# A change to a kernel

A Trainium2 kernel in raw Bass. Each change is traced through the code before it is run; then its result is given, and at the end why.

## The inputs

From the reference program:

~~~python
kernel_name = 'mk_sandwich_d4_jaxref_r8_18dee2'
~~~

The reference program's inputs, by name, type and shape:

~~~text
L0_attn_x: float32 [8, 256, 128]
L0_attn_qkv_w: float32 [128, 384]
L0_attn_qkv_b: float32 [384]
L0_attn_out_w: float32 [128, 128]
L0_attn_out_b: float32 [128]
L0_ffn_sg: float32 [352, 128]
L0_ffn_su: float32 [352, 128]
L0_ffn_sd: float32 [128, 352]
L0_ffn_rg: float32 [7, 352, 128]
L0_ffn_ru: float32 [7, 352, 128]
L0_ffn_rd: float32 [7, 128, 352]
L0_ffn_wr: float32 [7, 128]
L0_ffn_rb: float32 [7]
L1_attn_w_qkv: float32 [128, 384]
L1_attn_w_out: float32 [128, 128]
L1_attn_b_out: float32 [128]
L1_ffn_Wp1: float32 [128, 128]
L1_ffn_bp1: float32 [128]
L1_ffn_Wp2: float32 [128, 8]
L1_ffn_bp2: float32 [8]
L1_ffn_W1: float32 [8, 128, 256]
L1_ffn_b1: float32 [8, 256]
L1_ffn_W2: float32 [8, 256, 128]
L1_ffn_b2: float32 [8, 128]
L1_ffn_Wo: float32 [128, 128]
L1_ffn_bo: float32 [128]
L2_attn_Wq: float32 [128, 1024]
L2_attn_Wk: float32 [128, 256]
L2_attn_Wv: float32 [128, 256]
L2_attn_Wpost: float32 [1024, 128]
L2_ffn_Wp1: float32 [128, 128]
L2_ffn_bp1: float32 [128]
L2_ffn_Wp2: float32 [128, 8]
L2_ffn_bp2: float32 [8]
L2_ffn_W1: float32 [8, 128, 256]
L2_ffn_b1: float32 [8, 256]
L2_ffn_W2: float32 [8, 256, 128]
L2_ffn_b2: float32 [8, 128]
L2_ffn_Wo: float32 [128, 128]
L2_ffn_bo: float32 [128]
L3_attn_Wq: float32 [128, 128]
L3_attn_Wk: float32 [128, 128]
L3_attn_Wv: float32 [128, 128]
L3_attn_Wo: float32 [128, 128]
L3_ffn_centroid: float32 [8, 128]
L3_ffn_Wg: float32 [8, 128, 342]
L3_ffn_bg: float32 [8, 342]
L3_ffn_W1: float32 [8, 128, 342]
L3_ffn_b1: float32 [8, 342]
L3_ffn_W2: float32 [8, 342, 128]
L3_ffn_b2: float32 [8, 128]
~~~

## The kernel

This version passes the check below. Parts that the changes do not touch are left out, as marked.

~~~python
from contextlib import ExitStack
import numpy as np
import concourse.bass as bass
from concourse import mybir
F32 = mybir.dt.float32
F32R = mybir.dt.float32r
U32 = mybir.dt.uint32
BF16 = mybir.dt.bfloat16
ALU = mybir.AluOpType
ACT = mybir.ActivationFunctionType
AX = mybir.AxisListType.X
P = 128
SEQS = 8
SEQ = 256
T = SEQ // P
TILES = SEQS * T
NH = 16
NG = 4
HG = NH // NG
EPS = 1e-5
MASKED = -1e30
BANK = 512
D8 = 8
D64 = 64
# ... lines 25 to 32 left out
class Signal:
    def __init__(self, sem, per):
        self.sem, self.per = sem, per
    def credit(self, eng):
        eng.sem_inc(self.sem, DEPTH * self.per)
    def at(self, i, c, back=0):
        assert 1 <= c <= self.per and 0 <= back <= DEPTH
        return i * self.per + ((DEPTH - back) * self.per + c)
def own_wait(eng, sem):
    eng.sem_inc(sem, 1)
class Chain:
    def __init__(self, sem, per):
        self.sem, self.sig, self.per, self.n = sem, Signal(sem, per), per, 0
    def begin(self, i):
        self.i, self.n = i, 0
    def next(self):
        self.n += 1
        return self.sem
    def so_far(self):
        return self.sig.at(self.i, self.n)
    def end(self):
        assert self.n == self.per, f"{self.n} signals, not {self.per}"
def merge(*parts):
    parts = list(parts)
    while parts:
        for part in list(parts):
            if next(part, "end") == "end":
                parts.remove(part)
def skip(n):
    for _ in range(n):
        yield
def issue(part):
    for _ in part:
        pass
def pipeline(eng, front, back):
    issue(front(0, 0))
    with eng.Fori(0, (SEQS - 2) // 2) as t:
        merge(back(t * 2, 0), front(t * 2 + 1, 1))
# ... lines 71 to 76 stand in the diff
        self.sems = []
        ctx.callback(self.release)
        self.dve_waited, self.sp_waited = self.sem("dve_waited"), self.sem("sp_waited")
        self.ps = ctx.enter_context(nc.psum_tensor(f"{name}_banks", [P, 8, BANK], F32))
    def sb(self, name, shape, dt=F32):
        return self.ctx.enter_context(self.nc.sbuf_tensor(f"{self.name}_{name}", shape, dt))
    def sem(self, name):
        self.sems.append(self.nc.alloc_semaphore(name=f"{self.name}_{name}"))
        return self.sems[-1]
# ... lines 86 to 88 left out
    def sig(self, name, per):
        return Signal(self.sem(name), per)
class Norm:
# ... lines 92 to 100 left out
    CHAIN = 2
    def moments(self, nc, dve, chain, src):
        for j in range(self.n):
            last = nc.vector.bn_stats(self.stats[:, j, :], src(j))
        last.then_inc(chain.next(), 1)
        dve.wait_ge(chain.sem, chain.so_far())
# ... lines 107 to 109 left out
        last.then_inc(chain.next(), 1)
        dve.wait_ge(chain.sem, chain.so_far())
        nc.vector.tensor_scalar(self.var[:, :], self.mean_var[:, :, 1], EPS, None, ALU.add).then_inc(
# ... lines 113 to 120 left out
def add_normed(nc, dve, chain, norm, i, x, tile0, f):
    dve.wait_ge(norm.rstd_ready.sem, norm.rstd_ready.at(i, 1))
    for j in range(norm.n):
        last = norm.apply(nc, j, f[:, j, :], f[:, j, :])
    last.then_inc(chain.next(), 1)
    dve.wait_ge(chain.sem, chain.so_far())
    for j in range(norm.n):
        last = nc.vector.tensor_tensor(x[:, tile0 + j, :], x[:, tile0 + j, :], f[:, j, :], ALU.add)
    last.then_inc(chain.next(), 1)
def attention8(nc, g, layer, blob):
    causal, rope = layer == 0, layer == 1
    FILLS = 3 if causal else 4
    SCALE = float(D8) ** -0.5
    DV = D8 + 1
    COLS = 32
    x = g.x
    with ExitStack() as ctx:
        st = Stage(nc, ctx, f"a{layer}")
        ps = st.ps
        n_w = blob.shape[1]
        w = st.sb("w", [P, n_w])
        at, off = {}, 0
# ... lines 143 to 161 left out
        V = [st.sb(f"V{k}", [P, T, NH, COLS]) for k in range(2)]
        raw = [st.sb(f"raw{k}", [P, SEQ]) for k in range(2)]
        pick = st.sb("pick", [P, HG * DV])
        rowmax = st.sb("rowmax", [P, T, NH])
        mrow = [[st.sb(f"mrow{k}{j}", [NG, SEQ], F32R) for j in range(NG)] for k in range(2)]
        probs = [st.sb(f"probs{k}", [P, FILLS, BANK]) for k in range(2)]
        recip = st.sb("recip", [P, T, NH])
        cx = st.sb("cx", [P, T, P])
        cxT = st.sb("cxT", [P, SEQ])
# ... lines 171 to 174 left out
        y_ready, yT_ps, yT_ready = st.sig("y_ready", 1), st.sig("yT_ps", 1), st.sig("yT_ready", 1)
        qk_ps, qk_ready = st.sig("qk_ps", 1), st.sig("qk_ready", 1)
        hi_ready, lo_ready = st.sig("hi_ready", 1), st.sig("lo_ready", 1)
        v_ps, v_ready = st.sig("v_ps", 1), st.sig("v_ready", 1)
        stack_ps, stack_ready = st.sig("stack_ps", 4), st.sig("stack_ready", 4)
        score_ps, rowmax_ready = st.sig("score_ps", NG * FILLS), st.sig("rowmax_ready", NG * FILLS)
        max_ps, mrow_ready = st.sig("max_ps", NG), st.sig("mrow_ready", NG)
        mrow_placed = [st.sem(f"mrow_placed{j}") for j in range(NG)]
        sT_ps, exp_done = st.sig("sT_ps", NG * FILLS), st.sig("exp_done", NG * FILLS)
        pv_done, raw_ready, picked = st.sig("pv_done", NG), st.sig("raw_ready", NG), st.sig("picked", NG)
        cx_ready = st.sig("cx_ready", 1)
        cxT_ps, cxT_ready = st.sig("cxT_ps", 1), st.sig("cxT_ready", 1)
        out_ps, f_ready = st.sig("out_ps", 1), st.sig("f_ready", 1)
        front_chain = Chain(st.sem("dve_front"), Norm.CHAIN + (2 if rope else 0))
        back_chain = Chain(st.sem("dve_back"), Norm.CHAIN + 3)
        Q_HI, Q_LO, K_HI, K_LO = (4 * k for k in range(4))
        HEAD = 6
# ... lines 192 to 194 left out
        def _(sp):
# ... lines 196 to 200 left out
            def front(i, p):
                yield from skip(HEAD + FILLS + 2)
                for j in range(NG):
                    sp.wait_ge(mrow_ready.sem, mrow_ready.at(i, j + 1))
                    sp.dma_start(QT[p][32 * j + ROWS:32 * j + ROWS + 1, :, :].bitcast(F32),
                                 mrow[p][j][:, :].bitcast(F32)).then_inc(
                        mrow_placed[j], 16)
                    yield from skip(FILLS)
# ... lines 209 to 213 left out
            def front(i, p):
                norm_in.power(nc, pool, i, g.minus_half)
                yield
            def back(i, p):
                yield from skip(GROUPS + 2)
                norm_out.power(nc, pool, i, g.minus_half)
                yield
# ... lines 221 to 342 left out
            def to_sbuf(i, m):
                act.wait_ge(pv_done.sem, pv_done.at(i, m + 1))
                if m < 2:
                    act.wait_ge(picked.sem, picked.at(i, m + 3, 1))
                else:
                    act.wait_ge(picked.sem, picked.at(i, m - 1))
                nc.scalar.activation(raw[m % 2][:, :], ps[:, 6, 0:SEQ], ACT.Copy).then_inc(raw_ready.sem, 1)
# ... lines 350 to 523 left out
def load_experts(nc, g, layer, src_gu, src_down, w):
    width = F_EXP[layer]
    last_rows = width - (FC - 1) * P
    with ExitStack() as ctx:
        st = Stage(nc, ctx, f"w{layer}")
# ... lines 529 to 543 left out
        def _(sp):
# ... lines 545 to 552 left out
        def _(act):
# ... lines 554 to 561 left out
        def _(dve):
# ... lines 563 to 573 left out
def experts(nc, g, layer, blob, w):
# ... lines 575 to 582 left out
    with ExitStack() as ctx:
        st = Stage(nc, ctx, f"m{layer}")
        ps = st.ps
        wb = st.sb("w", [P, blob.shape[1]])
        at = columns(wb, MOE[layer])
# ... lines 588 to 620 left out
        y_ready, yT_ps, yT_ready = st.sig("y_ready", 1), st.sig("yT_ps", 1), st.sig("yT_ready", 1)
# ... lines 622 to 628 left out
        accT_ready, f_ps, f_ready = st.sig("accT_ready", 1), st.sig("f_ps", 1), st.sig("f_ready", 1)
        front_chain = Chain(st.sem("dve_front"), Norm.CHAIN + (9 if by_distance else 9))
        back_chain = Chain(st.sem("dve_back"), Norm.CHAIN + 2)
        block = ctx.enter_context(nc.Block())
        def run_pipeline(eng, front, back, finish):
            issue(front(0))
            merge(back(0), front(1))
            with eng.Fori(1, RUNS - 1) as t:
# ... lines 637 to 644 stand in the diff
        @block.gpsimd
        def _(pool):
            for s in [norm_in.rstd_ready, norm_out.rstd_ready, gated_done] + ([dist_ready] if by_distance else []):
                s.credit(pool)
            def front(k):
                yield from skip(6)
                norm_in.power(nc, pool, k, g.minus_half)
                yield from skip(8)
                if by_distance:
                    pool.wait_ge(d2_ready.sem, d2_ready.at(k, 1))
                    nc.gpsimd.tensor_tensor(score[:, :, :], score[:, :, :],
                                            g.plus_half[:, 0:RT * NE].rearrange("p (t e) -> p t e", t=RT),
                                            ALU.pow).then_inc(dist_ready.sem, 1)
            def back(i):
                for n in range(N):
# ... lines 660 to 667 left out
                    nc.gpsimd.tensor_tensor(gated[n % 2][0:r, :], gate[n % 2][0:r, :], weights[e % 2][0:r, :],
                                            ALU.mult).then_inc(gated_done.sem, 1)
                    yield
            def finish(i):
                yield from skip(7)
                norm_out.power(nc, pool, i, g.minus_half)
                yield
            run_pipeline(pool, front, back, finish)
        @block.vector
        def _(dve):
# ... lines 678 to 686 left out
            if by_distance:
# ... lines 688 to 692 left out
                nc.vector.tensor_tensor(c2[:, 0:NE], at["router"], at["router"], ALU.mult).then_inc(c2_sq, 1)
                dve.wait_ge(c2_sq, 1)
                nc.vector.tensor_scalar(c2[:, 2 * NE:3 * NE], at["router"], -2.0, None, ALU.mult).then_inc(c2_sq, 1)
# ... lines 696 to 800 left out
            def back(i):
                for n in range(N):
                    if n >= 1:
                        hidden(i, n - 1)
                    if n >= 2:
                        low_part(i, n - 2)
                    yield
# ... lines 808 to 977 left out
            def finish(i):
                for n in range(N - 3, N):
                    down(i, n)
                    yield
                yield
                pe.wait_ge(accT_ready.sem, accT_ready.at(i, 1))
                for t in range(RT):
                    last = nc.tensor.transpose(ps[:, 6, t * P:(t + 1) * P], accT[:, t * P:(t + 1) * P], g.ident[:, :])
                last.then_inc(f_ps.sem, 1)
                yield
# ... lines 988 to 992 left out
    at, off = {}, 0
    for name, width in names:
        at[name] = tensor[:, off:off + width]
# ... lines 996 to 1001 left out
        st = Stage(nc, ctx, f"f{layer}")
        ps = st.ps
        wb = st.sb("w", [P, blob.shape[1]])
        at = columns(wb, SEL)
# ... lines 1006 to 1018 left out
        y_ready, yT_ps, yT_ready = st.sig("y_ready", 1), st.sig("yT_ps", 1), st.sig("yT_ready", 1)
# ... lines 1020 to 1024 left out
        out_ps, f_ready = st.sig("out_ps", 1), st.sig("f_ready", 1)
        front_chain = Chain(st.sem("dve_front"), Norm.CHAIN + 2)
        back_chain = Chain(st.sem("dve_back"), Norm.CHAIN + 3)
# ... lines 1028 to 1031 left out
            def front(i, p):
                yield
                yield
                yield
                sp.wait_ge(chosen_ready.sem, chosen_ready.at(i, 1))
                own_wait(sp, st.sp_waited)
                sp.wait_ge(f_ready.sem, f_ready.at(i, 1, 2))
                own_wait(sp, st.sp_waited)
                e = sp.value_load(chosen[p][0:1, 0:1], min_val=0, max_val=NE - 1)
                sp.dma_start(expert[p][:, :], experts_dram[e, :, :]).then_inc(expert_loaded[p], 16)
                yield
# ... lines 1043 to 1047 left out
            def front(i, p):
                norm_in.power(nc, pool, i, g.minus_half)
                yield
            def back(i, p):
                yield
                yield
                norm_out.power(nc, pool, i, g.minus_half)
                yield
# ... lines 1056 to 1112 left out
            def front(i, p):
                yield
                act.wait_ge(yT_ps.sem, yT_ps.at(i, 1))
                act.wait_ge(h_ps.sem, h_ps.at(i, 2, 2))
                nc.scalar.activation(yT[p][:, :], ps[:, 0, 0:SEQ], ACT.Copy).then_inc(yT_ready.sem, 1)
                yield
                act.wait_ge(nav_ps.sem, nav_ps.at(i, 1))
                nc.scalar.activation(nav[:, :], ps[:, 1, 0:1], ACT.Gelu, bias=at["nav_b"]).then_inc(nav_ready.sem, 1)
                yield
            def back(i, p):
                act.wait_ge(expert_loaded[p], (i - p) * 8 + 16)
                for c in range(2):
                    act.wait_ge(h_ps.sem, h_ps.at(i, c + 1))
                    nc.scalar.activation(hT[:, c, :], ps[:, 2 + c, 0:SEQ], ACT.Gelu, bias=ex[p]["b1"][:, c:c + 1]).then_inc(
                        h_ready.sem, 1)
                yield
                act.wait_ge(r_ps.sem, r_ps.at(i, 1))
                nc.scalar.activation(rT[:, :], ps[:, 4, 0:SEQ], ACT.Identity, bias=ex[p]["b2"]).then_inc(r_ready.sem, 1)
                yield
# ... lines 1132 to 1174 left out
def channel_attention(nc, g, blob):
    SCALE = float(D8) ** -0.5
    x = g.x
    with ExitStack() as ctx:
        st = Stage(nc, ctx, "a3")
        ps = st.ps
        wb = st.sb("w", [P, blob.shape[1]])
        at = columns(wb, MIX)
# ... lines 1183 to 1187 left out
        top, neg_top, total, recip = (st.sb(n, [P, 1]) for n in ("top", "neg_top", "total", "recip"))
        cxT = st.sb("cxT", [P, SEQ])
# ... lines 1190 to 1192 left out
        y_ready, yT_ps, yT_ready = st.sig("y_ready", 1), st.sig("yT_ps", 1), st.sig("yT_ready", 1)
        qk_ps, qk_ready, v_ps, v_ready = (st.sig(n, 1) for n in ("qk_ps", "qk_ready", "v_ps", "v_ready"))
        z_ps, top_ready, exp_ready, zn_ready = (st.sig(n, 1) for n in ("z_ps", "top_ready", "exp_ready", "zn_ready"))
        cxT_ps, cxT_ready, out_ps, f_ready = (st.sig(n, 1) for n in ("cxT_ps", "cxT_ready", "out_ps", "f_ready"))
        front_chain = Chain(st.sem("dve_front"), Norm.CHAIN)
        back_chain = Chain(st.sem("dve_back"), Norm.CHAIN + 5)
        block = ctx.enter_context(nc.Block())
        @block.sync
        def _(sp):
            sp.dma_start(wb[:, :], blob).then_inc(loaded, 16)
        @block.gpsimd
        def _(pool):
            norm_in.rstd_ready.credit(pool)
            norm_out.rstd_ready.credit(pool)
            def front(i, p):
                norm_in.power(nc, pool, i, g.minus_half)
                yield
            def back(i, p):
                yield
                yield
                yield
                norm_out.power(nc, pool, i, g.minus_half)
                yield
            pipeline(pool, front, back)
        @block.vector
        def _(dve):
# ... lines 1219 to 1222 left out
            def front(i, p):
                front_chain.begin(i)
                norm_in.moments(nc, dve, front_chain, lambda j: x[:, i * T + j, :])
                dve.wait_ge(norm_in.rstd_ready.sem, norm_in.rstd_ready.at(i, 1))
                for j in range(T):
                    last = norm_in.apply(nc, j, y[:, j, :], x[:, i * T + j, :])
                last.then_inc(y_ready.sem, 1)
                yield
                front_chain.end()
# ... lines 1232 to 1258 left out
        def _(act):
# ... lines 1260 to 1262 left out
            def front(i, p):
                yield
                act.wait_ge(yT_ps.sem, yT_ps.at(i, 1))
                nc.scalar.activation(yT[:, :], ps[:, 0, 0:SEQ], ACT.Copy).then_inc(yT_ready.sem, 1)
                yield
                act.wait_ge(qk_ps.sem, qk_ps.at(i, 1))
                nc.scalar.activation(qk[p][:, :, :], ps[:, 1, :].rearrange("p (t d) -> p t d", t=T), ACT.Copy).then_inc(
                    qk_ready.sem, 1)
                act.wait_ge(v_ps.sem, v_ps.at(i, 1))
                nc.scalar.activation(vT[p][:, :], ps[:, 0, 0:SEQ], ACT.Copy).then_inc(v_ready.sem, 1)
                yield
            def back(i, p):
                act.wait_ge(top_ready.sem, top_ready.at(i, 1))
                act.wait_ge(zn_ready.sem, zn_ready.at(i, 1, 1))
                nc.scalar.activation(z_exp[:, :], z[:, :], ACT.Exp, bias=neg_top[:, :], scale=SCALE,
                                     accum_out=total[:, :]).then_inc(exp_ready.sem, 1)
                yield
                yield
                act.wait_ge(cxT_ps.sem, cxT_ps.at(i, 1))
                nc.scalar.activation(cxT[:, :], ps[:, 3, 0:SEQ], ACT.Copy).then_inc(cxT_ready.sem, 1)
                yield
            pipeline(act, front, back)
        @block.tensor
        def _(pe):
# ... lines 1287 to 1290 left out
            def front(i, p):
                yield
                pe.wait_ge(y_ready.sem, y_ready.at(i, 1))
                pe.wait_ge(v_ready.sem, v_ready.at(i, 1, 1))
                for t in range(T):
                    last = nc.tensor.transpose(ps[:, 0, t * P:(t + 1) * P], y[:, t, :], g.ident[:, :])
                last.then_inc(yT_ps.sem, 1)
                yield
                pe.wait_ge(yT_ready.sem, yT_ready.at(i, 1))
# ... lines 1300 to 1304 left out
                mm(ps[:, 0, 0:SEQ], at["wv"], yT[:, :], start=True, stop=True).then_inc(v_ps.sem, 1)
                yield
            def back(i, p):
# ... lines 1308 to 1315 left out
                pe.wait_ge(v_ready.sem, v_ready.at(i, 1))
                pe.wait_ge(cxT_ready.sem, cxT_ready.at(i, 1, 1))
                mm(ps[:, 3, 0:SEQ], zn[:, :], vT[p][:, :], start=True, stop=True).then_inc(cxT_ps.sem, 1)
                yield
                pe.wait_ge(cxT_ready.sem, cxT_ready.at(i, 1))
                pe.wait_ge(f_ready.sem, f_ready.at(i, 1, 1))
                for t in range(T):
                    last = mm(ps[:, 4, t * P:(t + 1) * P], cxT[:, t * P:(t + 1) * P], at["wo"], start=True, stop=True)
# ... lines 1324 to 1333 stand in the diff
        st = Stage(nc, ctx, "a2")
        ps = st.ps
        wb = st.sb("w", [P, blob.shape[1]])
        at = columns(wb, GQA)
        y = [st.sb(f"y{k}", [P, T, P]) for k in range(2)]
        f = st.sb("f", [P, T, P])
# ... lines 1340 to 1354 stand in the diff
        y_ready, yT_ps, yT_ready = st.sig("y_ready", 1), st.sig("yT_ps", 1), st.sig("yT_ready", 1)
        q_ps, q_hi_ready, q_lo_ready = st.sig("q_ps", NG), st.sig("q_hi_ready", NG), st.sig("q_lo_ready", NG)
        k_ps, k_hi_ready, k_lo_ready = st.sig("k_ps", 2), st.sig("k_hi_ready", 2), st.sig("k_lo_ready", 2)
        v_ps, v_ready = st.sig("v_ps", 1), st.sig("v_ready", 1)
        FILLS = 4
        score_ps, rowmax_ready = st.sig("score_ps", NG * FILLS), st.sig("rowmax_ready", NG * FILLS)
# ... lines 1361 to 1386 stand in the diff
            norm_out.rstd_ready.credit(pool)
# ... lines 1388 to 1412 stand in the diff
            dve.wait_ge(constants, 3)
            def front(i, p):
# ... lines 1415 to 1421 stand in the diff
                yield
                yield
                for j in range(NG):
                    dve.wait_ge(q_hi_ready.sem, q_hi_ready.at(i, j + 1))
# ... lines 1426 to 1431 left out
                for n in range(2):
                    dve.wait_ge(k_hi_ready.sem, k_hi_ready.at(i, n + 1))
                    bank = ps[:, (n + 1) % 2, :].rearrange("p (g t) -> p g t", g=2)
                    for half, rows in enumerate((slice(0, D64), slice(D64, P))):
                        last = nc.vector.tensor_tensor(K["lo"][p][rows, half, 2 * n:2 * n + 2, :], bank[rows],
                                                       K["hi"][p][rows, half, 2 * n:2 * n + 2, :].bitcast(F32),
# ... lines 1438 to 1447 stand in the diff
                    for n in range(FILLS):
                        c = j * FILLS + n
                        dve.wait_ge(score_ps.sem, score_ps.at(i, c + 1))
# ... lines 1451 to 1492 stand in the diff
                yield
                act.wait_ge(yT_ps.sem, yT_ps.at(i, 1))
                nc.scalar.activation(yT[:, :], ps[:, 0, 0:SEQ], ACT.Copy).then_inc(yT_ready.sem, 1)
                yield
                act.wait_ge(sT_ps.sem, sT_ps.at(i, NG * FILLS, 2))
                for j in range(NG):
                    act.wait_ge(q_ps.sem, q_ps.at(i, j + 1))
                    nc.scalar.activation(Q["hi"][p][:, 2 * j:2 * j + 2, :],
                                         ps[:, (j + 1) % 2, :].rearrange("p (h t) -> p h t", h=2), ACT.Copy).then_inc(
                        q_hi_ready.sem, 1)
                    if j == 1:
                        yield
                for n in range(2):
                    act.wait_ge(k_ps.sem, k_ps.at(i, n + 1))
                    bank = ps[:, (n + 1) % 2, :].rearrange("p (g t) -> p g t", g=2)
# ... lines 1508 to 1552 stand in the diff
            def front(i, p):
                yield
                pe.wait_ge(y_ready.sem, y_ready.at(i, 1))
                pe.wait_ge(mrow_ready.sem, mrow_ready.at(i, NG, 1))
                for t in range(T):
                    last = nc.tensor.transpose(ps[:, 0, t * P:(t + 1) * P], y[p][:, t, :], g.ident[:, :])
                last.then_inc(yT_ps.sem, 1)
                yield
                pe.wait_ge(yT_ready.sem, yT_ready.at(i, 1))
                for j in range(NG):
# ... lines 1563 to 1568 left out
                    last.then_inc(q_ps.sem, 1)
                    if j == 1:
                        yield
                for n in range(2):
                    pe.wait_ge(q_lo_ready.sem, q_lo_ready.at(i, n + 3))
                    for h in range(2):
                        o = 2 * n + h
                        last = mm(ps[:, (n + 1) % 2, h * SEQ:(h + 1) * SEQ], at["wk"][:, o * P:(o + 1) * P], yT[:, :],
                                  start=True, stop=True)
                    last.then_inc(k_ps.sem, 1)
                pe.wait_ge(k_lo_ready.sem, k_lo_ready.at(i, 1))
# ... lines 1580 to 1590 stand in the diff
                            else:
                                pe.wait_ge(rowmax_ready.sem, rowmax_ready.at(i, c - 1))
                            t, pair = n // 2, 2 * j + n % 2
                            for h in range(2):
# ... lines 1595 to 1614 stand in the diff
                    pe.wait_ge(exp_done.sem, exp_done.at(i, NG * FILLS - 1 + c, 1))
                else:
                    pe.wait_ge(exp_done.sem, exp_done.at(i, c - 1))
                t, pair = n // 2, 2 * j + n % 2
                keys = slice(t * P, (t + 1) * P)
                bank = ps[:, 4 + c % 2, :]
                mm(bank, ones_row[:, :], maxima[:, j, (n % 2) * BANK:(n % 2 + 1) * BANK], start=True, stop=False)
                for h in range(2):
                    o = bank[:, h * SEQ:(h + 1) * SEQ]
                    mm(o, K["hi"][p][:, h, j, keys], Q["hi"][p][:, pair, :], start=False, stop=False)
# ... lines 1625 to 1679 stand in the diff
}
class Globals:
    pass
def expert_weights(nc, ctx, layer):
    sb = lambda name, shape: ctx.enter_context(nc.sbuf_tensor(f"e{layer}_{name}", shape, F32R))
    return {f"{k}_{part}": sb(f"{k}_{part}", shape) for part in ("hi", "lo")
            for k, shape in (("gu", [P, NE, 2 * F_EXP[layer]]), ("down", [P, NE, FC, P]))}
def program(nc, a, out_dram, only=None):
    g = Globals()
    with ExitStack() as ctx:
        def sb(name, shape, dt=F32):
            return ctx.enter_context(nc.sbuf_tensor(name, shape, dt))
        g.x = sb("x", [P, TILES, P])
        g.ident = sb("ident", [P, P])
# ... lines 1694 to 1697 left out
        with nc.semaphore("x_loaded") as x_loaded, nc.Block() as block:
            @block.sync
            def _(sp):
                sp.dma_start(g.x[:, :, :], a["x"].rearrange("b (t p) d -> p (b t) d", p=P)).then_inc(x_loaded, 16)
                sp.dma_start(g.ident[:, :], a["ident"]).then_inc(x_loaded, 16)
# ... lines 1703 to 1705 left out
            def _(dve):
# ... lines 1707 to 1731 left out
        with nc.semaphore("x_stored") as x_stored, nc.Block() as block:
            @block.sync
            def _(sp):
                sp.dma_start(out_dram.rearrange("b (t p) d -> p (b t) d", p=P), g.x[:, :, :]).then_inc(x_stored, 16)
                sp.wait_ge(x_stored, 16)
def packed(inputs):
# ... lines 1738 to 1770 left out
    turned = qkv1[:, :2 * P].reshape(P, 2 * NH, 2, D8 // 2)[:, :, ::-1].reshape(P, 2 * P)
    a["att1"] = np.hstack([qkv1[:, :2 * P], turned, qkv1[:, 2 * P:], f32("L1_attn_w_out"), rows(f32("L1_attn_b_out")),
                           cos, sin])
    for k in (1, 2):
        c = lambda n: f32(f"L{k}_ffn_{n}")
        a[f"ffn{k}"] = np.hstack([c("Wp1"), cols(c("bp1")), c("Wp2"), rows(c("bp2")), c("Wo"), rows(c("bo"))])
        w2 = c("W2").reshape(NE, 2, P, P).transpose(0, 2, 1, 3).reshape(NE, P, 2 * P)
        a[f"experts{k}"] = np.concatenate([c("W1"), w2, c("b1").reshape(NE, 2, P).transpose(0, 2, 1),
# ... lines 1779 to 1786 stand in the diff
    iota = rows(np.arange(NE, dtype=np.float32))
    t = lambda k: f32(k).T
    pad = lambda v, n: np.pad(v, [(0, n - v.shape[0])] + [(0, 0)] * (v.ndim - 1))
    gate0, up0, down0 = (np.concatenate([f32(f"L0_ffn_r{c}"), f32(f"L0_ffn_s{c}")[None]]) for c in "gud")
    a["gu0"] = np.concatenate([gate0.transpose(0, 2, 1), up0.transpose(0, 2, 1)], axis=2)
    a["down0"] = down0.transpose(0, 2, 1)
    logit_bias = np.full((NE,), MASKED, np.float32)
# ... lines 1794 to 1816 left out
~~~

## The check

Each version is built for the chip and then run in the instruction-level simulator with its race detector on. The run must end, and the outputs must be finite and agree with the reference within bounds. A version can fail by a data race, a semaphore race, a deadlock, NaN or inf, wrong values, a read of memory that it has not written, or a refusal by the build. The simulator fills memory that was never written with NaN and refuses most reads of bytes that still belong to an earlier tile.

## Change 1, to the kernel above

~~~diff
--- before.py
+++ after.py
@@ -71,6 +71,16 @@
         merge(back(t * 2 + 1, 1), front(t * 2 + 2, 0))
     merge(back(SEQS - 2, 0), front(SEQS - 1, 1))
     issue(back(SEQS - 1, 1))
+def pipeline3(eng, front, back, finish):
+    issue(front(0, 0))
+    merge(back(0, 0), front(1, 1))
+    with eng.Fori(0, (SEQS - 2) // 2) as t:
+        merge(finish(t * 2), back(t * 2 + 1, 1), front(t * 2 + 2, 0))
+        merge(finish(t * 2 + 1), back(t * 2 + 2, 0), front(t * 2 + 3, 1))
+    merge(finish(SEQS - 2), back(SEQS - 1, 1))
+    issue(finish(SEQS - 1))
+def nothing(*_):
+    return iter(())
 class Stage:
     def __init__(self, nc, ctx, name):
         self.nc, self.ctx, self.name = nc, ctx, name
@@ -637,8 +647,6 @@
                 merge(finish(t - 1), back(t), front(t + 1))
             merge(finish(RUNS - 2), back(RUNS - 1))
             issue(finish(RUNS - 1))
-        def nothing(i):
-            return skip(0)
         @block.sync
         def _(sp):
             sp.dma_start(wb[:, :], blob).then_inc(loaded, 16)
@@ -1324,10 +1332,11 @@
                 last.then_inc(out_ps.sem, 1)
                 yield
             pipeline(pe, front, back)
-GQA = [("wq", NH * D64), ("wk", NG * P), ("wv", NG * D64), ("wpost", NH * D64)]
+GQA = [("wq", NH * D64), ("wk", NG * P), ("wv", NG * D64), ("wpost", NH * D64),
+       ("spread_sums", NH // 2 * P)]
 def grouped_attention(nc, g, blob):
     SCALE = float(D64) ** -0.5
-    DV = D64 + 1
+    COLS = 32
     PAIRS = NH // 2
     x = g.x
     with ExitStack() as ctx:
@@ -1340,15 +1349,17 @@
         yT = st.sb("yT", [P, SEQ])
         Q = {part: [st.sb(f"q_{part}{k}", [P, PAIRS, SEQ], F32R) for k in range(2)] for part in ("hi", "lo")}
         K = {part: [st.sb(f"k_{part}{k}", [P, 2, NG, SEQ], F32R) for k in range(2)] for part in ("hi", "lo")}
-        V = [st.sb(f"V{k}", [P, T, NG, DV]) for k in range(2)]
+        V = [st.sb(f"V{k}", [P, T, NG, D64]) for k in range(2)]
+        sum_cols = st.sb("sum_cols", [P, NG, COLS])
         rowmax = st.sb("rowmax", [P, T, NH])
         mrow = [st.sb(f"mrow{k}", [NG, SEQ], F32R) for k in range(NG)]
         maxima = st.sb("maxima", [P, NG, HG * SEQ], F32R)
         ones_row = st.sb("ones_row", [P, P], F32R)
         ones_raw = st.sb("ones_raw", [P, P])
         probs = [st.sb(f"probs{k}", [P, 4, BANK]) for k in range(2)]
-        recip = st.sb("recip", [P, HG])
-        cx = st.sb("cx", [P, T, NH * D64])
+        recip = st.sb("recip", [P, SEQ])
+        skip_y = st.sb("skip_y", [P, T, P])
+        craw = st.sb("craw", [P, PAIRS, SEQ])
         cxT = st.sb("cxT", [P, PAIRS, SEQ])
         norm_in, norm_out = Norm(st, "in", T), Norm(st, "out", T)
         loaded, constants = st.sem("loaded"), st.sem("constants_ready")
@@ -1361,26 +1372,28 @@
         max_ps, mrow_ready = st.sig("max_ps", NG), st.sig("mrow_ready", NG)
         mrow_placed = [st.sem(f"mrow_placed{j}") for j in range(NG)]
         sT_ps, exp_done = st.sig("sT_ps", NG * FILLS), st.sig("exp_done", NG * FILLS)
-        pv_done, cx_ready = st.sig("pv_done", NG * T), st.sig("cx_ready", NG * T)
-        cxT_ps, cxT_ready = st.sig("cxT_ps", NG), st.sig("cxT_ready", NG)
+        pv_done, craw_ready = st.sig("pv_done", NG), st.sig("craw_ready", NG)
+        recip_ready, recip_ps, cxT_ready = st.sig("recip_ready", 1), st.sig("recip_ps", NG), st.sig("cxT_ready", NG)
+        skip_ready = st.sig("skip_ready", 1)
         out_ps, f_ready = st.sig("out_ps", 1), st.sig("f_ready", 1)
         front_chain = Chain(st.sem("dve_front"), Norm.CHAIN)
-        back_chain = Chain(st.sem("dve_back"), Norm.CHAIN + 2 + NG * T)
+        back_chain = Chain(st.sem("dve_back"), Norm.CHAIN + 2)
+        HEAD = 5
+        FINISH = 8
         block = ctx.enter_context(nc.Block())
         @block.sync
         def _(sp):
             sp.dma_start(wb[:, :], blob).then_inc(loaded, 16)
             def front(i, p):
-                for _ in range(5):
-                    yield
+                yield from skip(HEAD + FILLS + 2)
                 for j in range(NG):
                     sp.wait_ge(mrow_ready.sem, mrow_ready.at(i, j + 1))
                     own_wait(sp, st.sp_waited)
                     sp.wait_ge(sT_ps.sem, sT_ps.at(i, (j + 1) * FILLS, 1))
                     sp.dma_start(maxima[0:1, j, :].rearrange("p (h q) -> p h q", h=HG).bitcast(F32),
                                  mrow[j][:, :].bitcast(F32)).then_inc(mrow_placed[j], 16)
-                    yield
-            pipeline(sp, front, lambda i, p: iter(()))
+                    yield from skip(FILLS)
+            pipeline3(sp, front, nothing, nothing)
         @block.gpsimd
         def _(pool):
             norm_in.rstd_ready.credit(pool)
@@ -1388,25 +1401,26 @@
             def front(i, p):
                 norm_in.power(nc, pool, i, g.minus_half)
                 yield
-            def back(i, p):
-                for _ in range(7):
-                    yield
+            def finish(i):
+                yield from skip(7)
                 norm_out.power(nc, pool, i, g.minus_half)
                 yield
-            pipeline(pool, front, back)
+            pipeline3(pool, front, nothing, finish)
         @block.vector
         def _(dve):
             for s in (norm_in.var_ready, norm_out.var_ready, y_ready, q_lo_ready, k_lo_ready, v_ready,
-                      rowmax_ready, cx_ready, f_ready, front_chain.sig, back_chain.sig):
+                      rowmax_ready, recip_ready, cxT_ready, skip_ready, f_ready, front_chain.sig, back_chain.sig):
                 s.credit(dve)
             for k in range(2):
                 for part in ("hi", "lo"):
                     nc.vector.memset(K[part][k][D64:P, 0, :, :].bitcast(F32), 0.0)
                     nc.vector.memset(K[part][k][0:D64, 1, :, :].bitcast(F32), 0.0)
-                nc.vector.memset(V[k][:, :, :, D64:DV], 1.0)
             nc.vector.memset(maxima[:, :, :].bitcast(F32), 0.0)
+            nc.vector.memset(sum_cols[:, :, :], 0.0)
             nc.vector.memset(ones_raw[:, :], 0.0).then_inc(constants, 1)
             dve.wait_ge(constants, 1)
+            for j in range(NG):
+                nc.vector.memset(sum_cols[:, j, :].rearrange("p (c r) -> p c r", r=NG)[:, :, j:j + 1], 1.0)
             nc.vector.memset(ones_raw[0:1, :], 1.0).then_inc(constants, 1)
             dve.wait_ge(constants, 2)
             nc.vector.tensor_copy(ones_row[:, :], ones_raw[:, :]).then_inc(constants, 1)
@@ -1415,7 +1429,7 @@
                 front_chain.begin(i)
                 norm_in.moments(nc, dve, front_chain, lambda j: x[:, i * T + j, :])
                 dve.wait_ge(norm_in.rstd_ready.sem, norm_in.rstd_ready.at(i, 1))
-                dve.wait_ge(f_ready.sem, f_ready.at(i, 1, 2))
+                dve.wait_ge(skip_ready.sem, skip_ready.at(i, 1, 2))
                 for j in range(T):
                     last = norm_in.apply(nc, j, y[p][:, j, :], x[:, i * T + j, :])
                 last.then_inc(y_ready.sem, 1)
@@ -1438,10 +1452,10 @@
                                                        ALU.subtract)
                     last.then_inc(k_lo_ready.sem, 1)
                 dve.wait_ge(v_ps.sem, v_ps.at(i, 1))
-                dve.wait_ge(pv_done.sem, pv_done.at(i, NG * T, 2))
-                nc.vector.tensor_copy(V[p][:, :, :, 0:D64],
+                dve.wait_ge(pv_done.sem, pv_done.at(i, NG, 2))
+                nc.vector.tensor_copy(V[p][:, :, :, :],
                                       ps[:, 1, :].rearrange("p (t g d) -> p t g d", t=T, g=NG)).then_inc(v_ready.sem, 1)
-                yield
+                yield from skip(HEAD - 3)
                 for j in range(NG):
                     if j == 0:
                         dve.wait_ge(max_ps.sem, max_ps.at(i, NG, 1))
@@ -1451,42 +1465,40 @@
                         t, h = n // 2, 4 * j + 2 * (n % 2)
                         nc.vector.reduce_max(rowmax[:, t, h:h + 2], ps[:, 2 + c % 2, :].rearrange("p (h k) -> p h k", h=2),
                                              AX).then_inc(rowmax_ready.sem, 1)
-                    yield
+                        yield
                 front_chain.end()
             def back(i, p):
+                yield from skip(FINISH)
+                dve.wait_ge(y_ready.sem, y_ready.at(i, 1))
+                nc.vector.tensor_copy(skip_y[:, :, :], y[p][:, :, :]).then_inc(skip_ready.sem, 1)
+                yield
+            def finish(i):
                 back_chain.begin(i)
+                dve.wait_ge(pv_done.sem, pv_done.at(i, NG))
+                nc.vector.reciprocal(recip[:, :], ps[:, 7, 0:SEQ]).then_inc(recip_ready.sem, 1)
                 yield
                 for j in range(NG):
-                    for t in range(T):
-                        dve.wait_ge(pv_done.sem, pv_done.at(i, j * T + t + 1))
-                        if t == 0 and j == 0:
-                            dve.wait_ge(cxT_ps.sem, cxT_ps.at(i, NG, 1))
-                        c = ps[:, 6, 0:HG * DV].rearrange("p (h d) -> p h d", h=HG)
-                        nc.vector.reciprocal(recip[:, :], c[:, :, D64]).then_inc(back_chain.next(), 1)
-                        dve.wait_ge(back_chain.sem, back_chain.so_far())
-                        nc.vector.tensor_tensor(
-                            cx[:, t, j * HG * D64:(j + 1) * HG * D64].rearrange("p (h d) -> p h d", h=HG), c[:, :, 0:D64],
-                            recip[:, :].rearrange("p (h o) -> p h o", o=1).to_broadcast([P, HG, D64]),
-                            ALU.mult).then_inc(cx_ready.sem, 1)
-                        dve.wait_ge(cx_ready.sem, cx_ready.at(i, j * T + t + 1))
+                    dve.wait_ge(recip_ps.sem, recip_ps.at(i, j + 1))
+                    dve.wait_ge(craw_ready.sem, craw_ready.at(i, j + 1))
+                    nc.vector.tensor_tensor(cxT[:, 2 * j:2 * j + 2, :], ps[:, 6, :].rearrange("p (h t) -> p h t", h=2),
+                                            craw[:, 2 * j:2 * j + 2, :], ALU.mult).then_inc(cxT_ready.sem, 1)
                     yield
-                yield
-                yield
                 dve.wait_ge(out_ps.sem, out_ps.at(i, 1))
-                nc.vector.tensor_tensor(f[:, :, :], ps[:, 7, 0:SEQ].rearrange("p (t d) -> p t d", t=T), y[p][:, :, :],
-                                        ALU.add).then_inc(f_ready.sem, 1)
+                dve.wait_ge(skip_ready.sem, skip_ready.at(i, 1))
+                nc.vector.tensor_tensor(f[:, :, :], ps[:, 7, SEQ:2 * SEQ].rearrange("p (t d) -> p t d", t=T),
+                                        skip_y[:, :, :], ALU.add).then_inc(f_ready.sem, 1)
+                yield
                 dve.wait_ge(f_ready.sem, f_ready.at(i, 1))
                 norm_out.moments(nc, dve, back_chain, lambda j: f[:, j, :])
-                yield
+                yield from skip(2)
                 add_normed(nc, dve, back_chain, norm_out, i, x, i * T, f)
                 dve.wait_ge(back_chain.sem, back_chain.so_far())
                 back_chain.end()
-                yield
-            pipeline(dve, front, back)
+            pipeline3(dve, front, back, finish)
         @block.scalar
         def _(act):
             nc.scalar.preload_act_table(ACT.Exp)
-            for s in (yT_ready, q_hi_ready, k_hi_ready, mrow_ready, exp_done, cxT_ready):
+            for s in (yT_ready, q_hi_ready, k_hi_ready, mrow_ready, exp_done, craw_ready):
                 s.credit(act)
             act.wait_ge(constants, 3)
             def front(i, p):
@@ -1508,45 +1520,42 @@
                     for half, rows in enumerate((slice(0, D64), slice(D64, P))):
                         last = nc.scalar.activation(K["hi"][p][rows, half, 2 * n:2 * n + 2, :], bank[rows], ACT.Copy)
                     last.then_inc(k_hi_ready.sem, 1)
-                yield
-                yield
+                yield from skip(HEAD - 1)
                 for j in range(NG):
+                    yield from skip(FILLS)
                     act.wait_ge(max_ps.sem, max_ps.at(i, j + 1))
                     pe_bank = j % 2
                     if j == 0:
                         act.wait_ge(sT_ps.sem, sT_ps.at(i, NG * FILLS, 1))
                     nc.scalar.activation(mrow[j][:, :], ps[0:NG, pe_bank, 0:SEQ], ACT.Copy, scale=-1.0).then_inc(
                         mrow_ready.sem, 1)
-                    yield
             def back(i, p):
-                for j in range(NG):
-                    if j < 2:
-                        act.wait_ge(pv_done.sem, pv_done.at(i, (j + 3) * T, 1))
-                    else:
-                        act.wait_ge(pv_done.sem, pv_done.at(i, (j - 1) * T))
+                for j in range(NG + 1):
                     for n in range(FILLS):
-                        c = j * FILLS + n
-                        act.wait_ge(sT_ps.sem, sT_ps.at(i, c + 1))
-                        nc.scalar.activation(probs[j % 2][:, n, :], ps[:, 4 + c % 2, :], ACT.Exp,
-                                             scale=SCALE).then_inc(exp_done.sem, 1)
-                    if j >= 2:
-                        transposed(i, j - 2)
-                    yield
-                transposed(i, 2)
-                yield
-                transposed(i, 3)
-                yield
-            def transposed(i, m):
-                act.wait_ge(cxT_ps.sem, cxT_ps.at(i, m + 1))
-                if m == 0:
-                    act.wait_ge(out_ps.sem, out_ps.at(i, 1, 1))
-                nc.scalar.activation(cxT[:, 2 * m:2 * m + 2, :], ps[:, 7, :].rearrange("p (h t) -> p h t", h=2),
-                                     ACT.Copy).then_inc(cxT_ready.sem, 1)
-            pipeline(act, front, back)
+                        if n == 0 and j > 1:
+                            to_sbuf(i, j - 2)
+                        if j < NG:
+                            if n == 0 and j < 2:
+                                act.wait_ge(pv_done.sem, pv_done.at(i, j + 3, 1))
+                            elif n == 0:
+                                act.wait_ge(pv_done.sem, pv_done.at(i, j - 1))
+                            c = j * FILLS + n
+                            act.wait_ge(sT_ps.sem, sT_ps.at(i, c + 1))
+                            nc.scalar.activation(probs[j % 2][:, n, :], ps[:, 4 + c % 2, :], ACT.Exp,
+                                                 scale=SCALE).then_inc(exp_done.sem, 1)
+                        yield
+                to_sbuf(i, NG - 1)
+                yield
+            def to_sbuf(i, m):
+                act.wait_ge(pv_done.sem, pv_done.at(i, m + 1))
+                act.wait_ge(cxT_ready.sem, cxT_ready.at(i, m + 1, 1))
+                nc.scalar.activation(craw[:, 2 * m:2 * m + 2, :], ps[:, 6, :].rearrange("p (h t) -> p h t", h=2),
+                                     ACT.Copy).then_inc(craw_ready.sem, 1)
+            pipeline3(act, front, back, nothing)
         @block.tensor
         def _(pe):
             mm = nc.tensor.matmul
-            for s in (yT_ps, q_ps, k_ps, v_ps, score_ps, max_ps, sT_ps, pv_done, cxT_ps, out_ps):
+            for s in (yT_ps, q_ps, k_ps, v_ps, score_ps, max_ps, sT_ps, pv_done, recip_ps, out_ps):
                 s.credit(pe)
             pe.wait_ge(loaded, 16)
             pe.wait_ge(constants, 3)
@@ -1580,11 +1589,11 @@
                 for t in range(T):
                     last = mm(ps[:, 1, t * SEQ:(t + 1) * SEQ], yT[:, t * P:(t + 1) * P], at["wv"], start=True, stop=True)
                 last.then_inc(v_ps.sem, 1)
-                yield
+                yield from skip(HEAD - 3)
                 pe.wait_ge(k_lo_ready.sem, k_lo_ready.at(i, 2))
                 for j in range(NG + 1):
-                    if j < NG:
-                        for n in range(FILLS):
+                    for n in range(FILLS):
+                        if j < NG:
                             c = j * FILLS + n
                             if c < 2:
                                 pe.wait_ge(rowmax_ready.sem, rowmax_ready.at(i, NG * FILLS - 1 + c, 1))
@@ -1595,20 +1604,20 @@
                                 last = mm(ps[:, 2 + c % 2, h * SEQ:(h + 1) * SEQ], Q["hi"][p][:, pair, t * P:(t + 1) * P],
                                           K["hi"][p][:, h, j, :], start=True, stop=True)
                             last.then_inc(score_ps.sem, 1)
-                    if j > 0:
-                        m = j - 1
-                        pe.wait_ge(rowmax_ready.sem, rowmax_ready.at(i, j * FILLS))
-                        if m == 0:
-                            pe.wait_ge(k_lo_ready.sem, k_lo_ready.at(i, 2))
-                        elif m == 1:
-                            pe.wait_ge(v_ready.sem, v_ready.at(i, 1))
-                        else:
-                            pe.wait_ge(mrow_ready.sem, mrow_ready.at(i, m - 1))
-                        for t in range(T):
-                            last = nc.tensor.transpose(ps[0:NG, m % 2, t * P:(t + 1) * P], rowmax[:, t, 4 * m:4 * m + 4],
-                                                       g.ident[:, :])
-                        last.then_inc(max_ps.sem, 1)
-                    yield
+                        if j > 0 and n == 1:
+                            m = j - 1
+                            pe.wait_ge(rowmax_ready.sem, rowmax_ready.at(i, j * FILLS))
+                            if m == 0:
+                                pe.wait_ge(k_lo_ready.sem, k_lo_ready.at(i, 2))
+                            elif m == 1:
+                                pe.wait_ge(v_ready.sem, v_ready.at(i, 1))
+                            else:
+                                pe.wait_ge(mrow_ready.sem, mrow_ready.at(i, m - 1))
+                            for t in range(T):
+                                last = nc.tensor.transpose(ps[0:NG, m % 2, t * P:(t + 1) * P], rowmax[:, t, 4 * m:4 * m + 4],
+                                                           g.ident[:, :])
+                            last.then_inc(max_ps.sem, 1)
+                        yield
             def scores(i, p, j, n):
                 c = j * FILLS + n
                 if c < 2:
@@ -1625,55 +1634,60 @@
                     mm(o, K["hi"][p][:, h, j, keys], Q["lo"][p][:, pair, :], start=False, stop=False)
                     last = mm(o, K["lo"][p][:, h, j, keys], Q["hi"][p][:, pair, :], start=False, stop=h == 1)
                 last.then_inc(sT_ps.sem, 1)
-            def values(i, p, j, t):
-                c = j * T + t
-                pe.wait_ge(exp_done.sem, exp_done.at(i, (j + 1) * FILLS))
-                if c == 0:
-                    pe.wait_ge(cx_ready.sem, cx_ready.at(i, NG * T, 1))
-                else:
-                    pe.wait_ge(cx_ready.sem, cx_ready.at(i, c))
-                for h in range(HG):
+            def values(i, p, m, u):
+                if u == 0:
+                    pe.wait_ge(exp_done.sem, exp_done.at(i, (m + 1) * FILLS))
+                    if m == 0:
+                        pe.wait_ge(cxT_ready.sem, cxT_ready.at(i, NG, 1))
+                    else:
+                        pe.wait_ge(craw_ready.sem, craw_ready.at(i, m))
+                for kt in range(T):
+                    for h in range(2):
+                        mm(ps[h * D64:(h + 1) * D64, 6, u * SEQ:(u + 1) * SEQ], V[p][:, kt, m, :],
+                           probs[m % 2][:, 2 * kt + u, h * SEQ:(h + 1) * SEQ], start=kt == 0, stop=kt == T - 1)
+                if u == 1:
+                    if m == 0:
+                        pe.wait_ge(f_ready.sem, f_ready.at(i, 1, 1))
                     for kt in range(T):
-                        s0 = (h % 2) * SEQ + t * P
-                        last = mm(ps[:, 6, h * DV:(h + 1) * DV], probs[j % 2][:, 2 * kt + h // 2, s0:s0 + P],
-                                  V[p][:, kt, j, :], start=kt == 0, stop=kt == T - 1)
-                last.then_inc(pv_done.sem, 1)
-            def transposed(i, m):
-                pe.wait_ge(cx_ready.sem, cx_ready.at(i, (m + 1) * T))
-                if m == 0:
-                    pe.wait_ge(f_ready.sem, f_ready.at(i, 1, 1))
-                else:
-                    pe.wait_ge(cxT_ready.sem, cxT_ready.at(i, m))
-                for h in range(2):
-                    for t in range(T):
-                        o = (2 * m + h) * P
-                        last = nc.tensor.transpose(ps[:, 7, h * SEQ + t * P:h * SEQ + (t + 1) * P], cx[:, t, o:o + P],
-                                                   g.ident[:, :])
-                last.then_inc(cxT_ps.sem, 1)
+                        for h in range(HG):
+                            last = mm(ps[h * COLS:(h + 1) * COLS, 7, 0:SEQ], sum_cols[:, m, :],
+                                      probs[m % 2][:, 2 * kt + h // 2, (h % 2) * SEQ:(h % 2 + 1) * SEQ],
+                                      start=m == 0 and kt == 0, stop=m == NG - 1 and kt == T - 1)
+                    last.then_inc(pv_done.sem, 1)
             def back(i, p):
-                for j in range(NG + 2):
+                for j in range(NG + 1):
+                    for n in range(FILLS):
+                        if j < NG:
+                            if n == 0:
+                                pe.wait_ge(mrow_placed[j], i * 16 + 16)
+                            scores(i, p, j, n)
+                        if j > 0 and n >= 2:
+                            values(i, p, j - 1, n - 2)
+                        yield
+            def finish(i):
+                yield
+                for j in range(NG + 1):
                     if j < NG:
-                        pe.wait_ge(mrow_placed[j], i * 16 + 16)
-                        scores(i, p, j, 0)
-                        scores(i, p, j, 1)
-                    if 0 < j <= NG:
-                        values(i, p, j - 1, 0)
-                    if j < NG:
-                        scores(i, p, j, 2)
-                        scores(i, p, j, 3)
-                    if 0 < j <= NG:
-                        values(i, p, j - 1, 1)
-                    if j >= 2:
-                        transposed(i, j - 2)
+                        pe.wait_ge(recip_ready.sem, recip_ready.at(i, 1))
+                        if j == 0:
+                            pe.wait_ge(craw_ready.sem, craw_ready.at(i, NG))
+                        else:
+                            pe.wait_ge(cxT_ready.sem, cxT_ready.at(i, j))
+                        for u in range(2):
+                            last = mm(ps[:, 6, u * SEQ:(u + 1) * SEQ], at["spread_sums"][:, (2 * j + u) * P:(2 * j + u + 1) * P],
+                                      recip[:, :], start=True, stop=True)
+                        last.then_inc(recip_ps.sem, 1)
+                    if j > 0:
+                        pe.wait_ge(cxT_ready.sem, cxT_ready.at(i, j))
+                        for pair in (2 * j - 2, 2 * j - 1):
+                            for t in range(T):
+                                last = mm(ps[:, 7, SEQ + t * P:SEQ + (t + 1) * P], cxT[:, pair, t * P:(t + 1) * P],
+                                          at["wpost"][:, pair * P:(pair + 1) * P], start=pair == 0 and t == 0,
+                                          stop=pair == PAIRS - 1)
+                        if j == NG:
+                            last.then_inc(out_ps.sem, 1)
                     yield
-                pe.wait_ge(cxT_ready.sem, cxT_ready.at(i, NG))
-                for t in range(T):
-                    for pair in range(PAIRS):
-                        last = mm(ps[:, 7, t * P:(t + 1) * P], cxT[:, pair, t * P:(t + 1) * P],
-                                  at["wpost"][:, pair * P:(pair + 1) * P], start=pair == 0, stop=pair == PAIRS - 1)
-                last.then_inc(out_ps.sem, 1)
-                yield
-            pipeline(pe, front, back)
+            pipeline3(pe, front, back, finish)
 ATT8 = {
     0: [("wqk", 2 * P), ("wv", P), ("wo", P), ("vb", P), ("ob", P), ("qkb", 2)],
     1: [("wqk", 2 * P), ("wrot", 2 * P), ("wv", P), ("wo", P), ("ob", P), ("cos", 2 * SEQ), ("sin", 2 * SEQ)],
@@ -1779,8 +1793,12 @@
                                            c("b2")[:, :, None]], axis=2)
     wk = f32("L2_attn_Wk").reshape(P, NG, 1, D64)
     post = f32("L2_attn_Wpost").reshape(NH // 2, P, P).transpose(1, 0, 2).reshape(P, NH * D64)
+    spread_sums = np.zeros((P, NG, 2, 2, D64), np.float32)
+    for j in range(NG):
+        for h in range(HG):
+            spread_sums[32 * h + j, j, h // 2, h % 2] = 1.0
     a["att2"] = np.hstack([f32("L2_attn_Wq"), np.broadcast_to(wk, (P, NG, 2, D64)).reshape(P, NG * P),
-                           f32("L2_attn_Wv"), post])
+                           f32("L2_attn_Wv"), post, spread_sums.reshape(P, -1)])
     head = np.arange(P) // D8
     blocks = np.where(head[:, None] == head[None, :], 0.0, MASKED).astype(np.float32)
     a["att3"] = np.hstack([f32("L3_attn_Wq").T, f32("L3_attn_Wk").T, f32("L3_attn_Wv").T, f32("L3_attn_Wo").T, blocks])
~~~

### Trace

1. Hunks in order.
   - `pipeline3` is added, merging `finish(i)`, `back(i+1)` and `front(i+2)`. A module-level `nothing` replaces the local one in `experts`.
   - `GQA` gains `spread_sums` (1024 columns), and `DV` becomes `COLS = 32`.
   - Buffers: `V` loses its ones column, `cx` goes, `sum_cols`, `skip_y` and `craw` arrive, and `recip` becomes [P, 256].
   - Signals: `cx_ready` and `cxT_ps` go; `craw_ready`, `recip_ready`, `recip_ps` and `skip_ready` arrive. `pv_done` drops to NG per trip. `HEAD = 5`, `FINISH = 8`.
   - SP skips 11 rounds, then FILLS per group. Pool's `norm_out` moves to `finish`.
   - DVE yields once per fill; a y copy goes to `skip_y`; reciprocal, scale and residual are in `finish`.
   - ACT does one exp per yield, with `skip(HEAD - 1)` and `skip(FILLS)` before each `mrow`, and `to_sbuf` into `craw`.
   - PE does one fill per yield, PV into bank 6, sums into bank 7 columns 0:256, out into bank 7 columns 256:512.
   - `packed` builds `spread_sums`.

2. Does `pipeline3` cover every sequence? The prologue is front 0, then back 0 with front 1. Trip t=0 runs finish 0, back 1, front 2, then finish 1, back 2, front 3. Trip t=2 runs finish 4, back 5, front 6, then finish 5, back 6, front 7. The tail is finish 6 with back 7, then finish 7. All eight appear, with p = i mod 2. `nothing(*_)` returns an empty iterator for one or two arguments.

3. Are the space and new operands sound? `cx` (8 KiB) is traded for `craw` (8 KiB). `spread_sums` adds 4 KiB, and `skip_y`, `recip` and `sum_cols` add about 2.5 KiB. Some sizes are left out, so no total forms. The new matmul outputs start at partitions 0/64 and 0/32/64/96, which are legal column tiles. They span 256 fp32 columns at most, within one bank.

4. Is the arithmetic layout right? Fill n holds t = n//2 and pair = 2j + n%2, and `values` reads `probs[..][:, 2 * kt + u, h * SEQ..]`, which is head 4m+2u+h. It lands in rows 64h of `craw` pair 2m+u. `sum_cols[:, m, :]` has ones at columns 4c+m, so row 32h+m of bank 7 gets the group m sum of head h. `spread_sums[32 * h + j, j, h // 2, h % 2]` picks that row into 64 columns at (2j+u)*128. These agree.

5. Do the accumulation flags hold in bank 7? Sums start at m=0, kt=0 once in each of four quadrants. By the Trainium skill's PSUM page `first_mm` clears the bank over the written quadrants. Other m accumulate in columns 0:256 with bits set. Out uses `start=pair == 0 and t == 0`; its t=1 half then meets clear bits and overwrites. Out waits `recip_ready`, and the next sums wait `f_ready.at(i, 1, 1)`. In bank 6, u=1's start clears the finished u=0 bits only, so nothing is lost.

6. Are the single buffers `skip_y` and `recip` guarded? DVE finish reads `skip_y` in round 5 and waits `f_ready` in round 6; back copies in round 8. `recip` is rewritten after `pv_done` of the next sequence, and DVE had already waited `recip_ps` at NG. `y[p]` is overwritten after `skip_ready` two back, and DVE had passed `v_ps` of that sequence, which follows PE's transposes. The back chain count is 2+2, matching `Norm.CHAIN + 2`.

7. Credits: DVE credits `recip_ready, cxT_ready, skip_ready`; ACT credits `craw_ready`; PE credits `recip_ps`. `cxT_ready.at(0, NG, 1)` equals exactly the credit. No first wait lacks its credit.

8. Now the ACT rounds in `merge(back(0, 0), front(1, 1))`.
   - `back` does the exp for c = 4j+n and yields after each n, so round r issues exp c = r. `to_sbuf` appears at rounds 8, 12, 16 and 20.
   - `front` yields in round 0, in round 1 after yT, and in round 2 after Q groups 0 and 1. In round 3 it does Q 2, 3 and K, then yields in rounds 3, 4, 5 and 6. `skip(FILLS)` takes rounds 7 to 10.
   - Round 11 therefore issues `max_ps.at(i, 1)` and then, with j == 0, `act.wait_ge(sT_ps.sem, sT_ps.at(i, NG * FILLS, 1))`.
   - `merge` takes back before front, so exps c = 0..11, twelve in all, stand ahead of this wait in ACT's stream.

9. What does that wait need? For i = 1, `at(1, 16, 1)` is 16 + (DEPTH-1)*16 + 16 = DEPTH*16 + 16. The credit is DEPTH*16, so all sixteen score fills of back(0) must be complete. This holds for any DEPTH.

10. Can PE produce sixteen fills with twelve exps done? `scores` for c >= 2 waits `exp_done.at(i, c - 1)`.
    - c=12 needs 11 exps: met.
    - c=13 needs 12: met.
    - c=14 needs 13: exp c=12 is in ACT round 12, behind the round-11 wait.

    So `sT_ps` stops at credit+14 and ACT waits for credit+16. ScalarE's queue is strict FIFO, and the wait precedes those exps in the same instruction stream, so nothing passes it.

11. Could the round count be off by enough to save it? Exp c=12 must precede the wait, at least. Every ACT yield of `front` is printed or in the diff: three, then four, then four, giving round 11. PE still needs exp c=13 before c=15, so the wait would have to fall in round 13 or later. In the old code back issued four exps per yield and this wait stood in round 5, after all sixteen; the change to one exp per yield removed that margin.

12. Can ACT be held earlier by something else? PE's front issues scores from round 5 and `max_ps` for m=0 at round 10, before PE's c=14 scores. Its `rowmax_ready` comes from DVE rounds 5 to 8. The `max_ps` wait thus passes and ACT reaches the `sT_ps` wait. SP's wait on fills (j+1)*FILLS one back hurts nobody at this point.

13. Weighing: the layout, PSUM flags, credits and new buffers close. The cycle ACT `sT_ps` 16 → PE c=14 → `exp_done` 13 → ACT exp 12 is fixed by program order. It arises in the first merge of `grouped_attention` on every schedule, before `pipeline3`'s loop. The forecast is a deadlock.

Verdict before the run: it deadlocks (chance of passing: 4 in 100).

### Result

The version deadlocked.

~~~text
DeadlockException: Deadlock detected!
simulate(): machine quiescent with 28 timeline(s) still parked — deadlock:
  core 0 I-8198: parked on SemWait { wait: SyncWait { sync_type: semaphore, id: 123, ant_name: Some("a2_mrow_ready"), wait_mode: sem_ge_imm, wait_value: Some(13), wait_reg: None }, receive_overhead_ns: 0 }
  core 0 I-8316: parked on SemWait { wait: SyncWait { sync_type: semaphore, id: 103, ant_name: Some("a2_in_var_ready"), wait_mode: sem_ge_reg, wait_value: None, wait_reg: Some("Pool_tmp_8313") }, receive_overhead_ns: 35 }
  core 0 I-8483: parked on SemWait { wait: SyncWait { sync_type: semaphore, id: 120, ant_name: Some("a2_score_ps"), wait_mode: sem_ge_imm, wait_value: Some(58), wait_reg: None }, receive_overhead_ns: 7 }
  core 0 I-9052: parked on SemWait { wait: SyncWait { sync_type: semaphore, id: 128, ant_name: Some("a2_sT_ps"), wait_mode: sem_ge_imm, wait_value: Some(48), wait_reg: None }, receive_overhead_ns: 8 }
[cut]
~~~

## Trying a fix

Steps 8 to 10 of the trace found this cycle. The message's `a2_sT_ps` value 48 is ACT's wait for all sixteen fills of sequence 0, and `a2_score_ps` 58 is DVE at sequence 1's tenth fill, behind PE's c=14. Each `mrow[j]` needs only its own group's fills.

~~~diff
--- before.py
+++ after.py
@@ -1526,6 +1526,5 @@
                     act.wait_ge(max_ps.sem, max_ps.at(i, j + 1))
                     pe_bank = j % 2
-                    if j == 0:
-                        act.wait_ge(sT_ps.sem, sT_ps.at(i, NG * FILLS, 1))
+                    act.wait_ge(sT_ps.sem, sT_ps.at(i, (j + 1) * FILLS, 1))
                     nc.scalar.activation(mrow[j][:, :], ps[0:NG, pe_bank, 0:SEQ], ACT.Copy, scale=-1.0).then_inc(
                         mrow_ready.sem, 1)
~~~

The waits for 4, 8, 12 and 16 fills stand in ACT rounds 11, 15, 19 and 23, behind the exps that those fills need. PE passes `mrow_placed[j]` before group j's fills, so the old DMA has read `mrow[j]` before ACT overwrites it. No count or buffer changes. The loop with `finish` has never run, so a second fault in the new rounds or PSUM sharing remains the main risk; its printed waits close. Chance of passing: 85 in 100.

The patched version stopped with an error in the simulator.

~~~text
RuntimeError: I-10005: start=False matmul into a2_banks outside an open accumulation group in that PSUM bank (none started, already stopped, or the data belongs to another group): missing start=True?
~~~

### A second try, on top of the first

The first deadlock no longer shows; the run now stops at another fault that it hid. Which matmul I-10005 is cannot be read from the message. In `a2_banks` the printed `start=False` matmuls are the score fills, unchanged; the sums, each quadrant of which has its own `start` at m=0, kt=0; and the new output product. That product starts only at pair 0, t=0, over columns 256:384 of bank 7, and at pair 7 its matmul for t=1, columns 384:512, has `start=False` and comes after t=0's stop. It is the likely culprit. Giving t=1 its own start inside the pair loop would clear t=0's bits while t=0 still accumulates. The repair tried here is two closed groups in sequence: t outside, pairs inside, once `cxT_ready` reaches NG, as before the change.

~~~diff
--- before.py
+++ after.py
@@ -1677,13 +1677,12 @@
                                       recip[:, :], start=True, stop=True)
                         last.then_inc(recip_ps.sem, 1)
-                    if j > 0:
+                    if j == NG:
                         pe.wait_ge(cxT_ready.sem, cxT_ready.at(i, j))
-                        for pair in (2 * j - 2, 2 * j - 1):
-                            for t in range(T):
+                        for t in range(T):
+                            for pair in range(PAIRS):
                                 last = mm(ps[:, 7, SEQ + t * P:SEQ + (t + 1) * P], cxT[:, pair, t * P:(t + 1) * P],
-                                          at["wpost"][:, pair * P:(pair + 1) * P], start=pair == 0 and t == 0,
+                                          at["wpost"][:, pair * P:(pair + 1) * P], start=pair == 0,
                                           stop=pair == PAIRS - 1)
-                        if j == NG:
-                            last.then_inc(out_ps.sem, 1)
+                        last.then_inc(out_ps.sem, 1)
                     yield
             pipeline3(pe, front, back, finish)
~~~

Each half now opens, accumulates eight pairs and closes before the next opens, and t=1's start clears only bits of finished data. The sums were read before `recip_ready`, and the next ones wait for `f_ready`. `out_ps` still comes once, in round 5, ahead of the PE round 7 that needs `f_ready`. No buffer or signal count changes. The risks are that I-10005 was a quadrant sum instead, or that a third fault lies behind it. Chance of passing: 82 in 100.

The patched version passed the check.

The run confirms that both stops are gone and outputs agree; it was not run on a chip. The deadlock is cured. The second patch meets the simulator's group rule, and orders more than trn2 needs: the output products stood in `finish` rounds 2 to 5, and now all wait for round 5. A separate `start` matmul over columns 256:512 with a zero product, much as the `maxima` product opens a whole bank for the score fills, and with `stop` only on the last matmul as there, might open both halves and keep the spread. The second cause's list of `start=False` matmuls is incomplete: PV in bank 6 has `start=kt == 0`. No run named I-10005's line, but the second patch changes only the output product, so the pass places the fault there and not in the sums or PV.

## Why change 1 failed

The deadlock follows from the code: each engine meets its waits in program order, and `merge` fixes that order. Before the change four exps per yield put all sixteen ahead of this wait, which stood in round 5. A chip would hang too (not run).

The second fault has another rule, which is the simulator's: as the message puts it, a `start=False` matmul must not fall outside an open accumulation group in that PSUM bank (none started, already stopped, or the data belongs to another group). The output product had one `start` for two halves of 128 columns, and t=0's `stop` at pair 7 came before t=1's last matmul. Before the change each half had its own `start`, and all its pairs ran before the other half began. Moving the pair loop outside t made one `start` per half impossible, because the second would clear the bits of the first half while it still accumulates.

On trn2, by the Trainium skill's PSUM page, the first `start` clears the whole bank's bits in the written quadrants. The t=1 half would then overwrite and later add, so this second fault would give right sums there.

The trace in hindsight. Steps 8 to 10 decided the forecast, and they hold. Step 9 left DEPTH open, and the printed values give 2. Step 12's "DVE rounds 5 to 8" leans on left-out lines, though DVE's parked wait fits it.

Step 5 is right about the bits on trn2, but the simulator also asks for an open group, so step 13's count of the PSUM flags among the things that close did not carry over to the check. The deadlock hid this, since `finish` was never reached in the first run.

Steps 3, 4 and 6 were borne out as far as the check goes: the patched version was built, ran all eight sequences and agreed with the reference.

To carry over. When a merged software pipeline is re-cut into finer yields, recount for each engine which of its own increments precede each wait on the neighbouring sequence. A wait for a whole trip's fills is safe only if every exp that those fills depend on, and that the waiting engine itself issues, stands before it. When accumulation loops are swapped, check also that each `start=False` matmul falls in a group of its PSUM bank that is open and not yet stopped, since otherwise the simulator can stop with an error, as it did here; for the sums on trn2 it is enough that the bits are clear at the first write to those columns and stay set until the last.
